# A change to a kernel

A Trainium2 kernel in Tile. Each change is traced through the code before it is run; then its result is given, and at the end why.

## The inputs

The reference program's inputs, by name, type and shape:

~~~text
x: float32 [8, 192, 64, 64]
L0_conv_w1: float32 [24, 192]
L0_conv_b1: float32 [24]
L0_conv_a1: float32 [1]
L0_conv_w2: float32 [24, 192]
L0_conv_b2: float32 [24]
L0_conv_a2: float32 [1]
L0_conv_wa: float32 [192, 192]
L0_conv_ba: float32 [192]
L0_conv_aa: float32 [1]
L1_conv_m0: float32 [192, 3, 1]
L1_conv_m1: float32 [192, 3, 3]
L1_conv_m2: float32 [192, 3, 3]
L1_conv_m3: float32 [192, 1, 3]
L1_conv_b0: float32 [192, 3, 1]
L1_conv_b1: float32 [192, 3, 1]
L1_conv_b2: float32 [192, 3, 1]
L1_conv_b3: float32 [192, 1, 1]
L1_conv_f0: float32 [192, 3, 1]
L1_conv_f1: float32 [192, 3, 1]
L1_conv_f2: float32 [192, 3, 1]
~~~

## The kernel

This version passes the check below. Parts that the changes do not touch are left out, as marked.

~~~python
from collections import deque
from contextlib import ExitStack
import concourse.bass as bass
import concourse.tile as tile
from concourse import mybir
from concourse.masks import make_identity
from concourse._compat import with_exitstack
F32 = mybir.dt.float32
AF = mybir.ActivationFunctionType
ALU = mybir.AluOpType
AX = mybir.AxisListType
PSUM = bass.MemoryType.PSUM
@with_exitstack
def kernel_body(
    ctx: ExitStack,
    tc: tile.TileContext,
    x: bass.AP,
    w1t: bass.AP,
    b1: bass.AP,
    a1: bass.AP,
    w2t: bass.AP,
    b2: bass.AP,
    a2: bass.AP,
    wat: bass.AP,
    ba: bass.AP,
    aa: bass.AP,
    m0: bass.AP,
    m1: bass.AP,
    m2: bass.AP,
    m3: bass.AP,
    c0: bass.AP,
    c1: bass.AP,
    c2: bass.AP,
    c3: bass.AP,
    f0: bass.AP,
    f1: bass.AP,
    f2: bass.AP,
    out: bass.AP,
):
    nc = tc.nc
    B, C, H, W = x.shape
    N = H * W
    CR = w1t.shape[1]
    F = 512
    NB = N // F
    NC = NB // 2
    R = C // 3
# ... lines 48 to 59 stand in the diff
    work = ctx.enter_context(tc.tile_pool(name="work", bufs=1))
    small = ctx.enter_context(tc.tile_pool(name="small", bufs=2))
    dens = ctx.enter_context(tc.tile_pool(name="dens", bufs=1))
    ps_sc = ctx.enter_context(tc.tile_pool(name="ps_sc", bufs=1, space=PSUM))
    ps_mx = ctx.enter_context(tc.tile_pool(name="ps_mx", bufs=1, space=PSUM))
    ps_b = ctx.enter_context(tc.tile_pool(name="ps_b", bufs=1, space=PSUM))
    turns = []
    for i in range(2):
        turn = ps_b.tile([128, 2, F], F32, tag=f"b{i}", name=f"b{i}")
        turns.append(turn)
    ctx.enter_context(tc.manual_schedule())
    def load(t, b, c):
        for s in range(2):
# ... lines 73 to 95 stand in the diff
    nc.vector.tensor_scalar(gs, gs, 0.25, None, ALU.mult)
    for s in range(2):
        for i in range(2):
            nc.vector.tensor_copy(gq[:, s, :, i], gs)
    slope = const.tile([128, 3], F32, name="slope")
    for i, a in enumerate((a1, a2, aa)):
        nc.scalar.dma_start(out=slope[:, i : i + 1], in_=a.partition_broadcast(128))
    nslope = const.tile([128, 3], F32, name="nslope")
    nc.vector.tensor_scalar(nslope, slope, -1.0, None, ALU.mult)
    w1r = const.tile([128, 3, 128], F32, name="w1r")
    w2r = const.tile([128, 3, 128], F32, name="w2r")
    wa_sb = const.tile([128, 3, C], F32, name="wa_sb")
    bq = const.tile([128, 2], F32, name="bq")
    bk = const.tile([128, 2], F32, name="bk")
    ba_row = const.tile([128, C], F32, name="ba_row")
    one_row = const.tile([128, 128], F32, name="one_row")
    for t in (w1r, w2r, bq, ba_row, one_row):
        nc.vector.memset(t, 0.0)
    nc.vector.memset(one_row[0:1], 1.0)
    nc.vector.memset(one_row[R : R + 1], 1.0)
    nc.vector.tensor_reduce(out=bk[:, 0:1], in_=ident[:, CR::32], axis=AX.X, op=ALU.add)
    for k in range(4):
        nc.scalar.dma_start(out=bq[32 * k : 32 * k + CR, 0:1], in_=b1.unsqueeze(1))
# ... lines 119 to 128 stand in the diff
    sa = st[:, 6 * CR : 6 * CR + 3 * C].rearrange("p (g o) -> p g o", g=3)
    sb = st[:, 6 * CR + 3 * C : 6 * CR + 4 * C]
    for s in range(2):
        p = slice(R * s, R * s + R)
        nc.scalar.dma_start(out=s1[p], in_=w1t.rearrange("(r g) o -> r g o", g=3))
        nc.scalar.dma_start(out=s2[p], in_=w2t.rearrange("(r g) o -> r g o", g=3))
        nc.scalar.dma_start(out=sa[p], in_=wat.rearrange("(r g) o -> r g o", g=3))
        nc.scalar.dma_start(out=sb[R * s : R * s + 1], in_=ba.unsqueeze(0))
    for k in range(4):
        at = slice(32 * k, 32 * k + CR)
        nc.vector.tensor_copy(w1r[:, :, at], s1)
        p = slice(R * (k % 2), R * (k % 2) + R)
        nc.vector.tensor_copy(w2r[p, :, at], s2[p])
    for g in range(3):
        nc.vector.tensor_copy(
            wa_sb[:, g, :].rearrange("p (h r) -> p h r", h=3),
            sa[:, g, :].rearrange("p (r h) -> p h r", h=3),
        )
    for s in range(2):
        p = slice(R * s, R * s + 1)
        nc.vector.tensor_copy(
            ba_row[p].rearrange("p (h r) -> p h r", h=3),
            sb[p].rearrange("p (r h) -> p h r", h=3),
        )
    negmax = const.tile([128, 4, 128], F32, name="negmax")
    nc.gpsimd.memset(negmax, 0.0)
    mm = const.tile([128, 3, 24], F32, name="mm")
    cb = const.tile([128, 3, 10], F32, name="cb")
    ff = const.tile([128, 3, 9], F32, name="ff")
    for src, dst, at, n in (
        (m0, mm, 0, 3), (m1, mm, 3, 9), (m2, mm, 12, 9), (m3, mm, 21, 3),
        (c0, cb, 0, 3), (c1, cb, 3, 3), (c2, cb, 6, 3), (c3, cb, 9, 1),
        (f0, ff, 0, 3), (f1, ff, 3, 3), (f2, ff, 6, 3),
    ):
        for s in range(2):
            nc.scalar.dma_start(
                out=dst[R * s : R * s + R, :, at : at + n],
                in_=src.rearrange("(r g) i j -> r g (i j)", g=3),
            )
    wsp = const.tile([128, 3, 24], F32, name="wsp")
    tf = const.tile([128, 3, 9], F32, name="tf")
    la = const.tile([128, 3, 3], F32, name="la")
    lb = const.tile([128, 3, 3], F32, name="lb")
    lc = const.tile([128, 3, 9], F32, name="lc")
    sp = bufs[1][:, 0:432].rearrange("p (a g n) -> p a g n", a=6, g=3)
    e = sp[:, 0]
    nc.vector.scalar_tensor_tensor(e, mm, -1.0, mm, ALU.mult, ALU.max)
    nc.scalar.activation(e, e, AF.Exp, scale=-1.0)
    d = sp[:, 1]
    nc.vector.tensor_scalar(d, e, 2.0, None, ALU.add)
    nc.vector.reciprocal(d, d)
    s = sp[:, 2]
    nc.vector.tensor_tensor(s, e, d, ALU.mult)
    z = sp[:, 3]
    nc.vector.tensor_tensor(z, s, s, ALU.mult)
    p = sp[:, 4]
    nc.vector.tensor_scalar(p, z, 1.0 / 15.0, None, ALU.mult)
    for k in (13.0, 11.0, 9.0, 7.0, 5.0, 3.0):
        nc.vector.scalar_tensor_tensor(p, p, 1.0 / k, z, ALU.add, ALU.mult)
    nc.vector.scalar_tensor_tensor(p, p, 1.0, s, ALU.add, ALU.mult)
    nc.vector.tensor_scalar(d, mm, 0.0, None, ALU.max)
    nc.vector.scalar_tensor_tensor(wsp, p, 2.0, d, ALU.mult, ALU.add)
    nc.scalar.activation(tf, ff, AF.Tanh)
    q = sp[:, 5, :, 0:3]
    nc.vector.tensor_copy(lb, cb[:, :, 3:6])
    for j in range(3):
        w1j = wsp[:, :, 3 + j : 12 : 3]
        nc.vector.tensor_tensor(
            lc[:, :, j::3], w1j, tf[:, :, j : j + 1].to_broadcast([128, 3, 3]), ALU.mult
        )
        nc.vector.tensor_tensor(
            q, w1j, cb[:, :, j : j + 1].to_broadcast([128, 3, 3]), ALU.mult
        )
        nc.vector.tensor_tensor(lb, lb, q, ALU.add)
        dst = q if j else la
        nc.vector.tensor_tensor(
            dst, w1j, wsp[:, :, j : j + 1].to_broadcast([128, 3, 3]), ALU.mult
        )
        if j:
            nc.vector.tensor_tensor(la, la, q, ALU.add)
    wx = const.tile([128, 3, 2, 3], F32, name="wx")
    bx = const.tile([128, 2, 3, 2, 3], F32, name="bx")
    nc.vector.tensor_copy(wx[:, :, 0, :], wsp[:, :, 0:3])
    nc.vector.tensor_copy(wx[:, :, 1, :], la)
    for i, k in enumerate((-0.5, 0.5)):
        nc.vector.scalar_tensor_tensor(
            bx[:, i, :, 0, :], wsp[:, :, 0:3], k, cb[:, :, 0:3], ALU.mult, ALU.add
        )
        nc.vector.scalar_tensor_tensor(bx[:, i, :, 1, :], la, k, lb, ALU.mult, ALU.add)
    due = {}
    now = [0]
    def at(t, fn, cost=0.0, act=0.0, pe=0.0):
        due.setdefault(max(t, now[0]), []).append((fn, cost, act, pe))
# ... lines 222 to 238 stand in the diff
        while i < len(todo):
            fn, cost, act, pe = todo[i]
            fn()
            credit["DVE"] += pe - cost
            credit["ACT"] += pe - act
            i += 1
        due.pop(t, None)
# ... lines 246 to 265 stand in the diff
                loads.remove((kind, fn))
                fn()
            else:
                held.add(kind)
        density_step(t, rate)
    stats = {}
    norms = {}
# ... lines 273 to 279 stand in the diff
        nm = f"{key[0]}_{key[1]}"
        cell = {}
        def first():
# ... lines 283 to 305 stand in the diff
        def root():
            sq = cell["sq"] = small.tile([128, 1], F32, tag="sq", name=f"sq_{nm}")
            nc.scalar.activation(sq, cell["ve"], AF.Sqrt)
        def fourth():
            res, ve, sq = cell["res"], cell["ve"], cell["sq"]
            rq = small.tile([128, 1], F32, tag="rq", name=f"rq_{nm}")
            nc.vector.reciprocal(rq, sq)
            nc.vector.tensor_tensor(rq, rq, ve, ALU.mult)
            nc.vector.tensor_tensor(rq, rq, sq, ALU.add)
            nc.vector.tensor_scalar(rq, rq, 0.5, None, ALU.mult)
            nc.vector.reciprocal(res[:, 1:2], rq)
            norms[key] = res
            if key[1] == 1:
                nmr = small.tile([128, 1], F32, tag="nmr", name=f"nmr_{nm}")
                nc.vector.scalar_tensor_tensor(
                    nmr, res[:, 0:1], -1.0, res[:, 1:2], ALU.mult, ALU.mult
                )
                wn = small.tile([128, 3, 2, 3], F32, tag="wn", name=f"wn_{nm}")
                nc.vector.tensor_scalar(wn, wx, res[:, 1:2], None, ALU.mult)
                bn = small.tile([128, 2, 3, 2, 3], F32, tag="bn", name=f"bn_{nm}")
                for i in range(2):
                    nc.vector.scalar_tensor_tensor(
                        bn[:, i].rearrange("p a b c -> p (a b c)"),
                        wx.rearrange("p a b c -> p (a b c)"), nmr,
                        bx[:, i].rearrange("p a b c -> p (a b c)"), ALU.mult, ALU.add,
                    )
# ... lines 332 to 344 stand in the diff
        cell = {}
        def scale():
            for k, src, n in (("q", w1r, 2), ("k", w2r, 1), ("v", wa_sb, 1)):
                d = wf[k, b] = fold.tile(
                    [128, 3, src.shape[2]], F32, tag=f"w{k}", bufs=n, name=f"w{k}_{b}"
                )
                nc.scalar.activation(d, src, AF.Copy, scale=res[:, 1:2])
# ... lines 352 to 372 stand in the diff
            pf = cell["pf"]
# ... lines 374 to 389 stand in the diff
    for i in range(NC + 2):
        v = vpool.tile([128, 2, 4, C + 1], F32, tag=f"v{i}", name=f"v{i}")
# ... lines 392 to 504 stand in the diff
        return q[:, j // 2, a : a + 128]
    def max_step(m):
        b, n, i = m // IMG, m % IMG // STEPS, m % STEPS
        if b >= B:
# ... lines 509 to 515 stand in the diff
            r = slice(32 * g, 32 * g + CR)
            u = (k // 2) * F
            nc.tensor.matmul(
                sc[:, s, :], lhsT=tile_of(qt[b, n // 2], n, j)[r], rhs=kt[b][r, u : u + F],
                start=True, stop=True,
            )
        nc.vector.tensor_reduce(
            out=rowmax[b, n][:, j, k : k + 1], in_=sc, axis=AX.XY, op=ALU.max
        )
        if i == STEPS - 1:
            max_end(b, n)
    def max_end(b, n):
        rm = small.tile([128, 4], F32, tag="rn", name=f"rn_{b}_{n}")
        nm = negmax
        cell = {}
        def collect():
            nc.vector.tensor_reduce(
                out=rm, in_=rowmax.pop((b, n)), axis=AX.X, op=ALU.max, negate=True
# ... lines 534 to 552 stand in the diff
    loaded = {}
    def scores(t):
        b, n, p = t // IMG, t % IMG // STEPS, t % STEPS
        sc = ps_sc.tile([128, 2, F], F32, tag="sc", name=f"sc_{b}_{n}_{p}")
# ... lines 557 to 565 stand in the diff
            )
        return lambda: nc.scalar.activation(e, sc, AF.Exp)
    def attend(t):
        b, n, p = t // IMG, t % IMG // STEPS, t % STEPS
# ... lines 570 to 584 stand in the diff
        a = acc.pop((b, n))
        rc = small.tile([128, 4], F32, tag="rc", name=f"rc_{b}_{n}")
        o = [
            work.tile([128, 3, 2, R], F32, tag=f"o{k}", name=f"o{k}_{b}_{n}") for k in range(2)
        ]
        cell = {}
        def invert():
            nc.vector.reciprocal(rc, a[:, :, C])
        def evacuate(k):
            for j in (k, k + 2):
                nc.scalar.activation(
                    o[k][:, :, j // 2, :], a[:, j, 0:C].rearrange("p (g r) -> p g r", g=3),
# ... lines 597 to 603 stand in the diff
                        po[:, g, k * 128 : k * 128 + 128],
                        o[k][:, g].rearrange("p s r -> p (s r)"), ident,
                    )
        u = slice((n % 4) * 256, (n % 4) * 256 + 256)
        def residual():
            xcc = xc[b, n // 4]
            nc.vector.tensor_tensor(xcc[:, :, u], xcc[:, :, u], cell["po"][:, 0:3, :], ALU.add)
            at(now[0] + 1, stat, 1.3)
        def stat():
            for g in range(3):
# ... lines 614 to 628 stand in the diff
    class Unit:
        def __init__(self, b, c, g, s):
            self.key = b, c, g, s
            self.at = {}
            self.buf = {}
            self.todo = {"DVE": deque(), "ACT": deque()}
            self.left = {"l": 6, "t": 9, "z": 1}
            self.held = {"l": 0, "t": 0, "z": 0}
            add = self.add
            for i in range(3):
                add("ACT", ("t", 0, i), [], self.tanh0, makes="t")
                add("ACT", ("l", 1, i), [], self.linear, makes="l")
            for i in range(3):
                for j in range(3):
                    add(
                        "DVE", ("mix", i, j), [("t", 0, j), ("l", 1, i)], self.mix,
                        frees=("t", 0, j) if i == 2 else None,
                    )
                add("ACT", ("t", 1, i), [("mix", i, 2)], self.tanh, makes="t")
            for i in range(3):
                add("DVE", ("gate", 1, i), [("t", 1, i)], self.gate, frees=("t", 1, i))
            for i in range(3):
                add("ACT", ("l", 2, i), [("gate", 1, 0)], self.scaled, makes="l")
                for j in (1, 2):
                    add("DVE", ("add", 2, i, j), [("gate", 1, j), ("l", 2, i)], self.more)
                add("ACT", ("t", 2, i), [("add", 2, i, 2)], self.tanh, makes="t")
            for i in range(3):
                add("DVE", ("gate", 2, i), [("t", 2, i)], self.gate, frees=("t", 2, i))
            add("ACT", ("l", 3, 0), [("gate", 2, 0)], self.scaled, makes="z")
            for j in (1, 2):
                add("DVE", ("add", 3, 0, j), [("gate", 2, j), ("l", 3, 0)], self.more)
        def add(self, eng, name, after, fn, makes=None, frees=None):
            self.todo[eng].append((name, after, fn, makes, frees))
        def name(self, k):
            return "_".join(str(i) for i in (*k, *self.key))
        def take(self, k, kind):
            self.left[kind] -= 1
            self.held[kind] += 1
            self.buf[k] = bufs.pop(0)
            if kind == "z":
                zs[self.key] = self.buf[k]
        def give(self, k):
            self.held[k[0]] -= 1
            bufs.append(self.buf[k])
        def src(self):
            b, c, g, s = self.key
            return xc[b, c][:, g, :]
        def tanh0(self, k):
            b, c, g, s = self.key
            wn, bn = norms[b, 1]
            i = k[2]
            nc.scalar.activation(
                self.buf[k], self.src(), AF.Tanh, bias=bn[:, s, g, 0, i : i + 1],
                scale=wn[:, g, 0, i : i + 1],
            )
        def linear(self, k):
            b, c, g, s = self.key
            wn, bn = norms[b, 1]
            i = k[2]
            nc.scalar.activation(
                self.buf[k], self.src(), AF.Identity, bias=bn[:, s, g, 1, i : i + 1],
                scale=wn[:, g, 1, i : i + 1],
            )
        def tanh(self, k):
            nc.scalar.activation(self.buf[k], self.buf["l", k[1], k[2]], AF.Tanh)
        def scaled(self, k):
            g = self.key[2]
            n, i = k[1], k[2]
            w = 3 + 9 * (n - 1) + 3 * i
            nc.scalar.activation(
                self.buf[k], self.buf["l", n - 1, 0], AF.Identity,
                bias=cb[:, g, 3 * n + i : 3 * n + i + 1], scale=wsp[:, g, w : w + 1],
            )
        def stt(self, dst, src, factor):
            nc.vector.scalar_tensor_tensor(dst, src, factor, dst, ALU.mult, ALU.add)
        def mix(self, k):
            g, i, j = self.key[2], k[1], k[2]
            self.stt(self.buf["l", 1, i], self.buf["t", 0, j], lc[:, g, 3 * i + j : 3 * i + j + 1])
        def gate(self, k):
            g, n, i = self.key[2], k[1], k[2]
            f = 3 * n + i
            self.stt(self.buf["l", n, i], self.buf["t", n, i], tf[:, g, f : f + 1])
        def more(self, k):
            g, n, i, j = self.key[2], *k[1:]
            w = 3 + 9 * (n - 1) + 3 * i + j
            self.stt(self.buf["l", n, i], self.buf["l", n - 1, j], wsp[:, g, w : w + 1])
# ... lines 715 to 717 left out
            if (n, j) == (3, 2):
                for q in range(3):
                    self.give(("l", 2, q))
                b, c, g, s = self.key
                if s == 1:
                    ending(b, c, g)
        def need(self):
            most = dict(self.left, t=max(0, min(self.left["t"], 1 - self.held["t"])))
            return sum(most.values())
        def step(self, eng, t, older):
            todo = self.todo[eng]
            while todo and credit[eng] > 0:
                name, after, fn, makes, frees = todo[0]
                if any(self.at.get(a, t) >= t for a in after if eng == "ACT" or a[0] in "lt"):
                    return
                if makes and len(bufs) <= sum(u.need() for u in older) + len(endings):
# ... lines 734 to 737 left out
                fn(name)
                self.at[name] = t
# ... lines 740 to 742 left out
    def density_step(t, rate):
        credit["DVE"] = min(credit["DVE"] + rate, 2 * rate)
        act = ACT_RATE if t < last else rate
# ... lines 746 to 749 left out
        while units and not units[0].todo["DVE"]:
            units.popleft()
    def density(b):
        for c in range(2):
            for g in range(3):
                for s in range(2):
                    units.append(Unit(b, c, g, s))
    endings = []
    def ending(b, c, g):
        z = [zs.pop((b, c, g, i)) for i in range(2)]
        cell = {}
        def total():
            if not bufs:
                at(now[0] + 1, total)
                return
            endings.pop()
            t = now[0]
            s = cell["s"] = bufs.pop(0)
            nc.gpsimd.tensor_tensor(s, z[0], z[1], ALU.add)
            at(t + 2, signs, 0.0, 1.1)
            at(t + 4, sigmoids, 0.0, 4.7)
            at(t + 6, size, 0.0, 1.1)
            at(t + 7, store, 1.3)
        def signs():
            s = cell["s"]
            nc.scalar.activation(s, s, AF.Sign, scale=-1.0)
            for i in range(2):
                nc.gpsimd.tensor_tensor(z[i], z[i], s, ALU.mult)
            bufs.append(s)
        def sigmoids():
            for i in range(2):
                nc.scalar.activation(z[i], z[i], AF.Sigmoid)
            nc.gpsimd.tensor_tensor(z[0], z[1], z[0], ALU.subtract)
            bufs.append(z[1])
        def size():
            nc.scalar.activation(z[0], z[0], AF.Abs)
        def store():
            x_ = xc[b, c][:, g, :]
            nc.vector.scalar_tensor_tensor(x_, z[0], 1e-6, x_, ALU.max, ALU.add)
            bufs.append(z[0])
            for i in range(2):
                k = i * N // 2 + c * 2 * F
                nc.sync.dma_start(
                    out=ov[b, :, g, k : k + 2 * F], in_=x_[R * i : R * i + R]
                )
            if g == 2:
                xc.pop((b, c))
                free["xc"] += 1
        endings.append(0)
        at(now[0] + 1, total)
    def look(b, c, t, then):
        def begin():
            visit(b, c, "st")
            for g in range(3):
                at(now[0] + 3 + 2 * g, lambda g=g: stat(g), 0.7)
        def stat(g):
            norm_stat((b, 0), 3 * c + g, xi["st", b, c][:, g, :])
            if g == 2:
# ... lines 808 to 831 stand in the diff
            seen.append(0)
            if len(seen) == NC:
# ... lines 834 to 848 stand in the diff
                t = xpool.tile([128, 3, 2, F], F32, tag="xc", name=f"xc_{b}_{c}")
                for i in range(2):
                    load(t[:, :, i, :], b, 2 * c + i)
                xc[b, c] = t.rearrange("p g a n -> p g (a n)")
                loaded[b, c] = now[0] + 4
            at(t + 64 * c + 6, lambda fetch=fetch: request("xc", fetch))
    for c in range(NC):
        if c >= 2:
            visit(0, c, "st")
        for g in range(3):
            norm_stat((0, 0), 3 * c + g, xi["st", 0, c][:, g, :])
        leave(0, c, "st")
    def settle():
        while jobs or any(k <= now[0] + 8 for k in due):
            work_off(now[0], 0.0)
            now[0] += 1
    norm_end((0, 0), 3 * NC, 0, lambda: weights(0, lambda: None))
    settle()
    for c in range(NC):
        use(0, c, "kv", now[0], 1, c == 0, 1)
        settle()
    for m in range(LEAD):
        max_step(m)
# ... lines 872 to 878 stand in the diff
    for t in range(last):
        b = t // IMG
        if t % IMG == 0:
            within(b, t)
            if b + 1 < B:
                prepare(b + 1, t)
        now[0] = t
        run = scores(t + 1) if t + 1 < last else None
        max_step(t + LEAD)
        if run:
            run()
        attend(t)
        work_off(t, RATE - 1.215)
    t = last
    while due or units or jobs or loads:
        work_off(t, RATE)
        t += 1
def kernel(**inputs):
    import numpy as _np
    import concourse.bacc as _bacc
    import concourse.tile as _tile
    from concourse import mybir as _mybir
    from concourse.bass_utils import run_bass_kernel_spmd as _run
    given = [
        ("x", inputs["x"]),
        ("w1t", inputs["L0_conv_w1"].T),
        ("b1", inputs["L0_conv_b1"]),
        ("a1", inputs["L0_conv_a1"]),
        ("w2t", inputs["L0_conv_w2"].T),
        ("b2", inputs["L0_conv_b2"]),
        ("a2", inputs["L0_conv_a2"]),
        ("wat", inputs["L0_conv_wa"].T),
        ("ba", inputs["L0_conv_ba"]),
        ("aa", inputs["L0_conv_aa"]),
    ]
    for name in ("m0", "m1", "m2", "m3", "b0", "b1", "b2", "b3", "f0", "f1", "f2"):
        given.append((f"den_{name}", inputs[f"L1_conv_{name}"]))
    nc = _bacc.Bacc("TRN2", target_bir_lowering=False, num_devices=1)
    arrays, args = {}, []
    for name, a in given:
        a = _np.ascontiguousarray(a)
        arrays[f"in_{name}_dram"] = a
        args.append(nc.dram_tensor(f"in_{name}_dram", a.shape, _mybir.dt.from_np(a.dtype), kind="ExternalInput").ap())
    shape, dtype = (inputs["x"].shape, "float32")
    dt = _mybir.dt.from_np(_np.dtype(dtype))
    args.append(nc.dram_tensor("out_0_dram", shape, dt, kind="ExternalOutput").ap())
# ... lines 925 to 928 left out
~~~

## The check

Each version is built for the chip and then run in the instruction-level simulator with its race detector on. The run must end, and the outputs must be finite and agree with the reference within bounds. A version can fail by a data race, a semaphore race, a deadlock, NaN or inf, wrong values, a read of memory that it has not written, or a refusal by the build. The simulator fills memory that was never written with NaN and refuses most reads of bytes that still belong to an earlier tile. Tile gives a tile its slot at its first write; tiles of one tag take their slots in the order in which the code first writes them, while other ready work may be reordered; a deadlock over slots is found when the kernel is built. The race detector takes semaphore waits and drains, with what follows from them, as order. Queue order serves between TensorE's matmuls and transposes, except in the row-tile case below; on another engine it does not order a compute instruction's write after an earlier compute instruction's read, whatever the distance. It also counts as data races, when nothing orders them, two engines on one PSUM bank and 32-partition quadrant, reads included; two matmuls from different row tiles of one tiling mode into one bank and quadrant; and two Pool instructions in which different Q7 cores both read or both write the same 16 partitions, the cores being counted from each operand's start partition. A wait on an engine's compute instruction covers its earlier compute instructions. Most reads of SBUF or PSUM bytes last written under another tensor's name are refused, padding included.

## Change 1, to the kernel above

~~~diff
--- before.py
+++ after.py
@@ -48,12 +48,13 @@
     STEPS = 16
     IMG = NB * STEPS
     LEAD = STEPS + 6
+    ORDER = (0, 2, 1, 3)
     last = B * IMG
     xv = x.rearrange("b (r g) y z -> b r g (y z)", g=3)
     ov = out.rearrange("b (r g) y z -> b r g (y z)", g=3)
     const = ctx.enter_context(tc.tile_pool(name="const", bufs=1))
     xpool = ctx.enter_context(tc.tile_pool(name="xpool", bufs=3))
-    xin = ctx.enter_context(tc.tile_pool(name="xin", bufs=2))
+    xin = ctx.enter_context(tc.tile_pool(name="xin", bufs=1))
     vpool = ctx.enter_context(tc.tile_pool(name="vpool", bufs=1))
     fold = ctx.enter_context(tc.tile_pool(name="fold", bufs=1))
     kpool = ctx.enter_context(tc.tile_pool(name="kpool", bufs=2))
@@ -73,23 +74,30 @@
             at = s * N // 2 + c * F
             nc.sync.dma_start(out=t[R * s : R * s + R], in_=xv[b, :, :, at : at + F])
     xi = {}
+    spare = []
+    for i in range(2):
+        t = xin.tile([128, 3, F], F32, tag=f"xi{i}", name=f"xi{i}")
+        spare.append(t)
     free = {"xi": 2, "xc": 3}
     def visit(b, c, what):
         free["xi"] -= 1
-        t = xin.tile([128, 3, F], F32, tag="xi", name=f"xi_{what}_{b}_{c}")
+        t = xi[what, b, c] = spare.pop(0)
         load(t, b, c)
-        xi[what, b, c] = t
     def leave(b, c, what):
         free["xi"] += 1
-        xi.pop((what, b, c))
+        spare.append(xi.pop((what, b, c)))
     visit(0, 0, "st")
     visit(0, 1, "st")
+    bufs = []
+    for i in range(17):
+        buf = dens.tile([128, 2 * F], F32, tag=f"d{i}", name=f"d{i}")
+        bufs.append(buf)
     ident = const.tile([128, 128], F32, name="ident")
     make_identity(nc, ident)
     gavg = const.tile([128, 128], F32, name="gavg")
     gq = gavg.rearrange("p (s a b) -> p s a b", s=2, b=2)
     idq = ident.rearrange("p (s a b) -> p s a b", s=2, b=2)
-    gs = const.tile([128, R // 2], F32, name="gs")
+    gs = bufs[2][:, 0 : R // 2]
     nc.vector.tensor_tensor(gs, idq[:, 0, :, 0], idq[:, 0, :, 1], ALU.add)
     nc.vector.tensor_tensor(gs, gs, idq[:, 1, :, 0], ALU.add)
     nc.vector.tensor_tensor(gs, gs, idq[:, 1, :, 1], ALU.add)
@@ -119,10 +127,6 @@
         nc.scalar.dma_start(out=bk[32 * k : 32 * k + CR, 0:1], in_=b2.unsqueeze(1))
     for t in (bq, bk):
         nc.vector.tensor_scalar(t[:, 1:2], t[:, 0:1], -1.0, None, ALU.mult)
-    bufs = []
-    for i in range(17):
-        buf = dens.tile([128, 2 * F], F32, tag=f"d{i}", name=f"d{i}")
-        bufs.append(buf)
     st = bufs[0]
     s1 = st[:, 0 : 3 * CR].rearrange("p (g o) -> p g o", g=3)
     s2 = st[:, 3 * CR : 6 * CR].rearrange("p (g o) -> p g o", g=3)
@@ -222,17 +226,45 @@
     credit = {"DVE": 0.0, "ACT": 0.0}
     units = deque()
     jobs = []
-    guest = [0]
+    guest = [0, 0]
     stream = [False]
     loads = deque()
-    def job(parts, rank=3):
-        hold = max(p[0] + p[5] for p in parts)
-        jobs.append((rank, hold, parts))
+    def job(make, hold, rank=3, banks=1, cols=0):
+        jobs.append((rank, make, hold, banks, cols))
         jobs.sort(key=lambda j: j[0])
     def misc():
         return turns[(now[0] // STEPS + 1) % 2]
-    def request(kind, fn):
-        loads.append((kind, fn))
+    scratch = []
+    for k, cols in (("a", F), ("b", 2 * C)):
+        pair = []
+        for i in range(2):
+            u = work.tile([128, cols], F32, tag=f"pr{k}{i}", name=f"pr{k}{i}")
+            pair.append(u)
+        scratch.append(pair)
+    ready = [0, 0]
+    def start_job(t):
+        p = t % STEPS
+        for n, (rank, make, hold, banks, cols) in enumerate(jobs):
+            if stream[0] and (p < 3 or p + hold >= STEPS):
+                continue
+            at_ = [i for i in range(2) if guest[i] <= t]
+            if len(at_) < banks:
+                continue
+            k = [i for i in (1, 0) if ready[i] <= t and scratch[i][0].shape[1] >= cols]
+            if cols and not k:
+                continue
+            del jobs[n]
+            pm = misc()
+            for i in at_[:banks]:
+                guest[i] = t + hold + 1
+            if cols:
+                ready[k[0]] = t + 2
+            parts = make(pm if banks == 2 else pm[:, at_[0], :], scratch[k[0]] if cols else None)
+            for i, fn, cost, act, pe in parts:
+                at(t + i, fn, cost, act, pe)
+            return
+    def request(kind, fn, first=False):
+        (loads.appendleft if first else loads.append)((kind, fn))
     def run_due(t):
         todo = due.get(t, [])
         i = 0
@@ -246,20 +278,8 @@
     def work_off(t, rate):
         now[0] = t
         run_due(t)
-        while jobs and guest[0] <= t:
-            p = t % STEPS
-            fits = [
-                k for k, (_, hold, _) in enumerate(jobs)
-                if not stream[0] or (p >= 4 and p + hold < STEPS)
-            ]
-            if not fits:
-                break
-            _, hold, parts = jobs[fits[0]]
-            del jobs[fits[0]]
-            guest[0] = t + hold
-            for k, fn, cost, act, pe, _ in parts:
-                at(t + k, fn, cost, act, pe)
-            run_due(t)
+        start_job(t)
+        run_due(t)
         held = set()
         for kind, fn in list(loads):
             if free[kind] > 0 and kind not in held:
@@ -273,7 +293,7 @@
     def norm_stat(key, k, src):
         if key not in stats:
             stats[key] = small.tile(
-                [128, 24, 6], F32, tag="st", bufs=3, name=f"st_{key[0]}_{key[1]}"
+                [128, 24, 6], F32, tag="st", bufs=2, name=f"st_{key[0]}_{key[1]}"
             )
         nc.vector.bn_stats(stats[key][:, k, :], src)
     def norm_end(key, n, t, then=None):
@@ -283,23 +303,23 @@
             mv = cell["mv"] = small.tile([128, 2], F32, tag="mv", name=f"mv_{nm}")
             nc.vector.bn_aggr(mv, stats.pop(key)[:, 0:n, :])
         def mean():
-            pm = cell["pm"] = misc()
-            nc.tensor.matmul(pm[:, 0, 0:2], lhsT=gavg, rhs=cell["mv"], start=True, stop=True)
+            pm = cell["pm"]
+            nc.tensor.matmul(pm[:, 0:2], lhsT=gavg, rhs=cell["mv"], start=True, stop=True)
         def second():
             mv, pm = cell["mv"], cell["pm"]
             res = cell["res"] = small.tile([128, 2], F32, tag="nrm", bufs=4, name=f"nrm_{nm}")
-            nc.vector.tensor_copy(res, pm[:, 0, 0:2])
+            nc.vector.tensor_copy(res, pm[:, 0:2])
             dv = cell["dv"] = small.tile([128, 2], F32, tag="dv", name=f"dv_{nm}")
             nc.vector.tensor_tensor(dv[:, 0:1], mv[:, 0:1], res[:, 0:1], ALU.subtract)
             nc.vector.tensor_tensor(dv[:, 0:1], dv[:, 0:1], dv[:, 0:1], ALU.mult)
             nc.vector.tensor_copy(dv[:, 1:2], dv[:, 0:1])
         def variance():
             pm = cell["pm"]
-            nc.tensor.matmul(pm[:, 1, 0:2], lhsT=gavg, rhs=cell["dv"], start=True, stop=True)
+            nc.tensor.matmul(pm[:, 2:4], lhsT=gavg, rhs=cell["dv"], start=True, stop=True)
         def third():
             res, pm = cell["res"], cell["pm"]
             ve = cell["ve"] = small.tile([128, 1], F32, tag="ve", name=f"ve_{nm}")
-            nc.vector.tensor_tensor(ve, res[:, 1:2], pm[:, 1, 0:1], ALU.add)
+            nc.vector.tensor_tensor(ve, res[:, 1:2], pm[:, 2:3], ALU.add)
             nc.vector.tensor_scalar(ve, ve, 1e-5, None, ALU.add)
             at(now[0] + 1, root, 0.0, 2.8)
             at(now[0] + 2, fourth, 1.5)
@@ -332,13 +352,14 @@
                 norms[key] = wn, bn
             if then:
                 then()
-        def begin():
-            job([
-                (0, mean, 0.0, 0.0, 0.4, 0), (1, second, 0.8, 0.0, 0.0, 0),
-                (2, variance, 0.0, 0.0, 0.4, 0), (3, third, 0.4, 0.0, 0.0, 1),
-            ], 1 if key[1] else 3)
+        def make(pm, _):
+            cell["pm"] = pm
+            return [
+                (0, mean, 0.0, 0.0, 0.4), (1, second, 0.8, 0.0, 0.0),
+                (2, variance, 0.0, 0.0, 0.4), (3, third, 0.4, 0.0, 0.0),
+            ]
         at(t, first, 0.4)
-        at(t + 1, begin)
+        at(t + 1, lambda: job(make, 3, 1 if key[1] else 3))
     wf = {}
     def weights(b, then):
         res = norms[b, 0]
@@ -352,21 +373,21 @@
             mb = cell["mb"] = fold.tile([128, 128], F32, tag="mb", name=f"mb_{b}")
             nc.vector.tensor_copy(mb, res[:, 0:1].to_broadcast([128, 128]))
         def products():
-            pf = cell["pf"] = misc()
+            pf = cell["pf"]
             p = slice(0, R)
             for g in range(3):
                 nc.tensor.matmul(
-                    pf[:, 0, 0:2], lhsT=wf["q", b][p, g, :], rhs=res[p, 0:2],
+                    pf[:, 0:2], lhsT=wf["q", b][p, g, :], rhs=res[p, 0:2],
                     start=g == 0, stop=g == 2,
                 )
             for g in range(3):
                 nc.tensor.matmul(
-                    pf[:, 0, 2:4], lhsT=wf["k", b][:, g, :], rhs=res[:, 0:2],
+                    pf[:, 2:4], lhsT=wf["k", b][:, g, :], rhs=res[:, 0:2],
                     start=g == 0, stop=g == 2,
                 )
             for g in range(3):
                 nc.tensor.matmul(
-                    pf[:, 1, 0:C], lhsT=cell["mb"][p], rhs=wf["v", b][p, g, :],
+                    pf[:, 4 : 4 + C], lhsT=cell["mb"][p], rhs=wf["v", b][p, g, :],
                     start=g == 0, stop=g == 2,
                 )
         def offsets():
@@ -374,16 +395,17 @@
             for k, src, at_, n in (("bq", bq, 0, 2), ("bk", bk, 2, 1)):
                 d = wf[k, b] = fold.tile([128, 2], F32, tag=k, bufs=n, name=f"{k}_{b}")
                 nc.vector.tensor_tensor(
-                    d[:, 0:1], src[:, 0:1], pf[:, 0, at_ : at_ + 1], ALU.subtract
+                    d[:, 0:1], src[:, 0:1], pf[:, at_ : at_ + 1], ALU.subtract
                 )
                 nc.vector.tensor_scalar(d[:, 1:2], d[:, 0:1], -1.0, None, ALU.mult)
             d = wf["ba", b] = fold.tile([128, C], F32, tag="ba", name=f"ba_{b}")
-            nc.vector.tensor_tensor(d, ba_row, pf[:, 1, 0:C], ALU.subtract)
+            nc.vector.tensor_tensor(d, ba_row, pf[:, 4 : 4 + C], ALU.subtract)
             then()
         at(now[0] + 1, scale, 0.3, 2.0)
-        at(now[0] + 3, lambda: job([
-            (0, products, 0.0, 0.0, 2.0, 0), (1, offsets, 1.0, 0.0, 0.0, 1),
-        ]))
+        def make(pf, _):
+            cell["pf"] = pf
+            return [(0, products, 0.0, 0.0, 2.0), (1, offsets, 1.0, 0.0, 0.0)]
+        at(now[0] + 3, lambda: job(make, 1))
     kt = {}
     vt = {}
     vtiles = []
@@ -392,113 +414,80 @@
         nc.gpsimd.memset(v[:, :, :, C : C + 1], 1.0)
         vtiles.append(v)
     qt = {}
-    def prelu(dst, src, nm, bias, nslope):
-        n = 1
-        for k in src.shape[1:]:
-            n *= k
-        parts = []
+    def prelu(dst, src, bias, nslope, u):
         def first():
-            for i in range(2):
-                u = work.tile([128, 768], F32, tag=f"pr{i}", name=f"pr{i}_{nm}")
-                parts.append(u)
-            for u, sign, k in zip(parts, (1.0, -1.0), (0, 1)):
-                u = u[bias[1], 0:n] if bias else u[:, 0:n]
-                if len(src.shape) == 3:
-                    u = u.rearrange("p (a n) -> p a n", a=src.shape[1])
-                if bias:
-                    nc.scalar.activation(
-                        u, src, AF.Relu, bias=bias[0][bias[1], k : k + 1], scale=sign
-                    )
-                else:
-                    nc.scalar.activation(u, src, AF.Relu, scale=sign)
+            for i, sign in enumerate((1.0, -1.0)):
+                b_ = bias[:, i : i + 1] if bias is not None else 0.0
+                nc.scalar.activation(u[i], src, AF.Relu, bias=b_, scale=sign)
         def last():
-            for i, d in enumerate(dst):
-                m = n // len(dst)
-                a, c_ = (
-                    u[bias[1] if bias else slice(0, 128), m * i : m * i + m] for u in parts
-                )
-                if len(d.shape) == 3:
-                    a, c_ = (u.rearrange("p (a n) -> p a n", a=d.shape[1]) for u in (a, c_))
-                nc.vector.scalar_tensor_tensor(d, c_, nslope, a, ALU.mult, ALU.add)
+            nc.vector.scalar_tensor_tensor(dst, u[1], nslope, u[0], ALU.mult, ALU.add)
         return first, last
-    def keys(b, c, what, done=None):
+    H = F // 2
+    def keys(b, c, h, what, done=None):
         t = xi[what, b, c]
-        cell = {}
-        def begin():
+        def make(pk, u):
             if b not in kt:
                 kt[b] = kpool.tile([128, N // 4], F32, tag="k", name=f"k_{b}")
-            pk = misc()
             for g in range(3):
                 nc.tensor.matmul(
-                    pk[:, 0, :], lhsT=wf["k", b][:, g, :], rhs=t[:, g, :], start=g == 0, stop=g == 2
+                    pk[:, 0:H], lhsT=wf["k", b][:, g, :], rhs=t[:, g, h * H : h * H + H],
+                    start=g == 0, stop=g == 2,
                 )
-            p = slice(64 * (c % 2), 64 * (c % 2) + 64)
-            u = (c // 2) * F
-            cell["first"], cell["last"] = prelu(
-                [kt[b][p, u : u + F]], pk[p, 0, :], f"k_{b}_{c}", (wf["bk", b], p), nslope[p, 1:2]
-            )
             if done:
                 done()
-        job([
-            (0, begin, 0.0, 0.0, 2.6, 0), (1, lambda: cell["first"](), 0.0, 1.4, 0.0, 0),
-            (2, lambda: cell["last"](), 0.75, 0.0, 0.0, -1),
-        ])
-    def queries(b, c, what, done=None):
+            p = slice(64 * (c % 2), 64 * (c % 2) + 64)
+            at_ = (c // 2) * F + h * H
+            first, last = prelu(
+                kt[b][p, at_ : at_ + H], pk[p, 0:H], wf["bk", b][p], nslope[p, 1:2],
+                [x[p, 0:H] for x in u],
+            )
+            return [(0, lambda: None, 0.0, 0.0, 1.3), (1, first, 0.0, 0.9, 0.0), (2, last, 0.45, 0.0, 0.0)]
+        job(make, 1, cols=H)
+    def queries(b, c, h, what, done=None):
         t = xi[what, b, c]
-        every = slice(0, 128)
-        cell = {}
-        def begin():
-            q = qt[b, c] = work.tile([128, 2, F], F32, tag="q", bufs=2, name=f"q_{b}_{c}")
-            pq = cell["pq"] = misc()
+        def make(pq, u):
+            if (b, c) not in qt:
+                qt[b, c] = work.tile([128, 2, F], F32, tag="q", bufs=2, name=f"q_{b}_{c}")
+            pq = pq.rearrange("p (s n) -> p s n", s=2)
             for g in range(3):
                 for s in range(2):
                     p = slice(R * s, R * s + R)
                     nc.tensor.matmul(
-                        pq[:, s, :], lhsT=wf["q", b][p, g, :], rhs=t[p, g, :],
-                        start=g == 0, stop=g == 2,
+                        pq[:, s, :], lhsT=wf["q", b][p, g, :], rhs=t[p, g, h * H : h * H + H],
+                        start=g == 0 and s == 0, stop=g == 2, skip_group_check=True,
                     )
-            for s in range(2):
-                half(s)
             if done:
                 done()
-        def half(s):
-            cell[s] = prelu(
-                [qt[b, c][:, s, :]], cell["pq"][:, s, :], f"q_{b}_{c}_{s}", (wf["bq", b], every),
-                nslope[:, 0:1],
-            )
-        job([
-            (0, begin, 0.0, 0.0, 2.6, 0), (1, lambda: cell[0][0](), 0.0, 1.4, 0.0, 0),
-            (2, lambda: cell[0][1](), 0.75, 0.0, 0.0, 0),
-            (2, lambda: cell[1][0](), 0.0, 1.4, 0.0, 0),
-            (3, lambda: cell[1][1](), 0.75, 0.0, 0.0, -1),
-        ], 2)
-    def values(b, c, i, what, done=None):
+            first, last = prelu(
+                qt[b, c][:, :, h * H : h * H + H], pq, wf["bq", b], nslope[:, 0:1],
+                [x[:, 0:F].rearrange("p (s n) -> p s n", s=2) for x in u],
+            )
+            return [(0, lambda: None, 0.0, 0.0, 1.3), (1, first, 0.0, 1.4, 0.0), (2, last, 0.75, 0.0, 0.0)]
+        job(make, 1, 2, cols=F)
+    def values(b, c, k, what, done=None):
         t = xi[what, b, c]
-        cell = {}
-        def begin():
-            v = vt[b, c] = vtiles[(NC * b + c) % len(vtiles)]
-            pv = misc()
-            for j in range(2):
-                k = 2 * i + j
-                for g in range(4):
-                    for s in range(2):
-                        p = slice(R * s, R * s + R)
-                        nc.tensor.matmul(
-                            pv[:, s, j * C : j * C + C],
-                            lhsT=t[p, g, k * 128 : k * 128 + 128] if g < 3 else one_row[p],
-                            rhs=wf["v", b][p, g, :] if g < 3 else wf["ba", b][p],
-                            start=g == 0, stop=g == 3,
-                        )
-            cell["first"], cell["last"] = prelu(
-                [v[:, s, 2 * i : 2 * i + 2, 0:C] for s in range(2)],
-                pv[:, :, 0 : 2 * C], f"v_{b}_{c}_{i}", None, nslope[:, 2:3],
-            )
+        def make(pv, u):
+            if (b, c) not in vt:
+                vt[b, c] = vtiles.pop(0)
+            v = vt[b, c]
+            pv = pv[:, 0 : 2 * C].rearrange("p (s n) -> p s n", s=2)
+            for g in range(4):
+                for s in range(2):
+                    p = slice(R * s, R * s + R)
+                    nc.tensor.matmul(
+                        pv[:, s, :],
+                        lhsT=t[p, g, k * 128 : k * 128 + 128] if g < 3 else one_row[p],
+                        rhs=wf["v", b][p, g, :] if g < 3 else wf["ba", b][p],
+                        start=g == 0 and s == 0, stop=g == 3, skip_group_check=True,
+                    )
             if done:
                 done()
-        job([
-            (0, begin, 0.0, 0.0, 2.8, 0), (1, lambda: cell["first"](), 0.0, 1.62, 0.0, 0),
-            (2, lambda: cell["last"](), 1.2, 0.0, 0.0, -1),
-        ])
+            first, last = prelu(
+                v[:, :, k, 0:C], pv, None, nslope[:, 2:3],
+                [x[:, 0 : 2 * C].rearrange("p (s n) -> p s n", s=2) for x in u],
+            )
+            return [(0, lambda: None, 0.0, 0.0, 1.4), (1, first, 0.0, 1.1, 0.0), (2, last, 0.62, 0.0, 0.0)]
+        job(make, 1, cols=2 * C)
     rowmax = {}
     def tile_of(q, n, j):
         a = (n % 2) * 256 + (j % 2) * 128
@@ -509,7 +498,9 @@
             return
         if i == 0:
             rowmax[b, n] = small.tile([128, 4, 4], F32, tag="rm", bufs=3, name=f"rm_{b}_{n}")
-        j, k = divmod(i, 4)
+        odd = (m - LEAD) % STEPS < STEPS // 2
+        j, k = divmod((i - (LEAD + (0 if odd else 8))) % STEPS, 2)
+        k = 2 * k + odd
         sc = ps_mx.tile([128, 2, F], F32, tag="mx", name=f"mx_{b}_{n}_{i}")
         for s in range(2):
             g = 2 * (k % 2) + s
@@ -534,19 +525,20 @@
             )
             nc.vector.tensor_copy(nm[:, :, CR::32], rm.unsqueeze(2).to_broadcast([128, 4, 4]))
         def turn():
-            pt = cell["pt"] = misc()
+            pt = cell["pt"]
             for t in range(4):
-                nc.tensor.transpose(pt[:, 0, t * 128 : (t + 1) * 128], nm[:, t, :], ident)
+                nc.tensor.transpose(pt[:, t * 128 : (t + 1) * 128], nm[:, t, :], ident)
         def add():
             u = (n % 2) * 256
             q = qt[b, n // 2][:, :, u : u + 256]
             nc.vector.tensor_tensor(
-                q, q, cell["pt"][:, 0, :].rearrange("p (s t) -> p s t", s=2), ALU.add
-            )
-        def begin():
-            job([(0, turn, 0.0, 0.0, 0.8, 0), (1, add, 0.7, 0.0, 0.0, 1)], 0)
+                q, q, cell["pt"].rearrange("p (s t) -> p s t", s=2), ALU.add
+            )
+        def make(pt, _):
+            cell["pt"] = pt
+            return [(0, turn, 0.0, 0.0, 0.8), (1, add, 0.7, 0.0, 0.0)]
         at(now[0], collect, 0.4)
-        at(now[0] + 1, begin)
+        at(now[0] + 1, lambda: job(make, 2, 0))
     ex = {}
     acc = {}
     xc = {}
@@ -557,9 +549,9 @@
         e = ex[t] = work.tile([128, 2, F], F32, tag="e", bufs=2, name=f"e_{b}_{n}_{p}")
         u = (n % 2) * 256
         for s in range(2):
-            g = 2 * (p % 2) + s
+            g = 2 * (p // 8) + s
             r = slice(32 * g, 32 * g + CR + 1)
-            k = (p // 2) * 128
+            k = (p % 8) * 128
             nc.tensor.matmul(
                 sc[:, s, :], lhsT=kt[b][r, k : k + 128], rhs=qt[b, n // 2][r, :, u : u + 256],
                 start=True, stop=True,
@@ -570,15 +562,17 @@
         if p == 0:
             acc[b, n] = turns[(b * NB + n) % 2].rearrange("p a (j c) -> p (a j) c", j=2)
         a, e = acc[b, n], ex.pop(t)
-        v = vt[b, 2 * (p // 8) + p % 2]
+        v = vt[b, ORDER[p // 4]]
         for s in range(2):
             for j in range(4):
                 nc.tensor.matmul(
                     a[:, j, 0 : C + 1], lhsT=e[:, s, j * 128 : j * 128 + 128],
-                    rhs=v[:, s, p // 2 % 4, :],
+                    rhs=v[:, s, p % 4, :],
                     start=p == 0 and s == 0 and j % 2 == 0, stop=p == STEPS - 1 and s == 1,
                     skip_group_check=True,
                 )
+        if n == NB - 1 and p % 4 == 3:
+            vtiles.append(v)
         if p == STEPS - 1:
             finish(b, n, t)
     def finish(b, n, t):
@@ -597,7 +591,7 @@
                     AF.Copy, scale=rc[:, j : j + 1],
                 )
         def turn():
-            po = cell["po"] = misc().rearrange("p a (j c) -> p (a j) c", j=2)
+            po = cell["po"]
             for k in range(2):
                 for g in range(3):
                     nc.tensor.transpose(
@@ -614,15 +608,18 @@
                 norm_stat((b, 1), 3 * n + g, xc[b, n // 4][:, g, u])
             if n == NB - 1:
                 norm_end((b, 1), 3 * NB, now[0] + 1, lambda: density(b))
+        def make(po, _):
+            cell["po"] = po.rearrange("p a (j c) -> p (a j) c", j=2)
+            return [(0, turn, 0.0, 0.0, 1.3), (1, residual, 1.0, 0.0, 0.0)]
         def begin():
             if now[0] >= loaded.get((b, n // 4), 2 * last):
-                job([(0, turn, 0.0, 0.0, 1.3, 0), (1, residual, 1.0, 0.0, 0.0, 1)], 1)
+                job(make, 2, 1, 2)
             else:
                 at(now[0] + 1, begin)
         at(t + 1, invert, 0.2)
         for k in range(2):
             at(t + 2 + k, lambda k=k: evacuate(k), 0.0, 0.85)
-        at(t + 5, begin)
+        at(t + 4, begin)
     ACT_RATE = 2.9
     COST = {"DVE": 1.22, "ACT": 1.23, "TANH": 1.05}
     zs = {}
@@ -808,24 +805,25 @@
                 leave(b, c, "st")
                 then()
         at(t, lambda: request("xi", begin))
-    def use(b, c, what, t, k, q, v):
-        left = [k + q + 2 * v]
+    def use(b, c, what, t, k, q, v, after=0):
+        left = [2 * k + 2 * q + 4 * v]
         def done():
             left[0] -= 1
             if not left[0]:
                 leave(b, c, what)
         def begin():
             visit(b, c, what)
-            at(now[0] + 4, work)
+            at(max(now[0] + 4, after), work)
         def work():
-            if k:
-                keys(b, c, what, done)
-            if q:
-                queries(b, c, what, done)
+            for h in range(2):
+                if q:
+                    queries(b, c, h, what, done)
+                if k:
+                    keys(b, c, h, what, done)
             if v:
-                for i in range(2):
+                for i in range(4):
                     values(b, c, i, what, done)
-        at(t, lambda: request("xi", begin))
+        at(t, lambda: request("xi", begin, what == "q"))
     def prepare(b, t):
         seen = []
         def then():
@@ -834,15 +832,18 @@
                 norm_end((b, 0), 3 * NC, now[0] + 1, lambda: weights(b, normed))
         def normed():
             for c in range(NC):
-                use(b, c, "kv", max(now[0], t + 56 + 12 * c), 1, 0, c < 2)
-            use(b, 0, "q", t + 97, 0, 1, 0)
+                use(b, c, "k", max(now[0], t + 44 + 6 * c), 1, 0, 0)
+            for i in range(2):
+                use(b, ORDER[i], "v", max(now[0], t + 70 + 10 * i), 0, 0, 1)
+            use(b, 0, "q", t + 93, 0, 1, 0, t + 97)
         for c in range(NC):
-            look(b, c, t + 4 + 12 * c, then)
-        for c in (2, 3):
-            use(b, c, "v", t + 112 + 6 * (c - 2), 0, 0, 1)
+            look(b, c, t + 2 + 8 * c, then)
+        for i in (2, 3):
+            use(b, ORDER[i], "v", t + 100 + 4 * i, 0, 0, 1, t + 108 + 4 * i)
+        use(b, 1, "q", t + 120, 0, 1, 0, t + IMG)
     def within(b, t):
-        for c in range(1, NC):
-            use(b, c, "q", t + 32 * (c - 1), 0, 1, 0)
+        for c in range(2 if b else 1, NC):
+            use(b, c, "q", t + 32 * (c - 1) - 6, 0, 1, 0, t + 32 * (c - 1))
         for c in range(2):
             def fetch(c=c):
                 free["xc"] -= 1
@@ -872,7 +873,8 @@
         settle()
     assert not due and not loads
     now[0] = 0
-    guest[0] = 0
+    guest[:] = 0, 0
+    ready[:] = 0, 0
     stream[0] = True
     RATE = 4.15
     scores(0)()
~~~

### Trace

1. Hunks in order.
   - `ORDER` is added. `xin` goes to bufs=1 with two permanent tiles, `xi0` and `xi1`, passed round through `spare`.
   - `bufs` is created earlier, and `gs` becomes a view of `bufs[2]`.
   - The job queue now hands out PSUM banks singly: `guest` per bank, `ready` per scratch pair, tags `pra0/1` and `prb0/1`.
   - The `st` tag drops to 2 slots. Norm and weight products use one bank.
   - `keys`, `queries` and `values` are cut into halves or quarters, one bank each. `vtiles` becomes a free list.
   - `max_step` changes its (j, k) order. `scores` and `attend` change their key order.
   - Finish jobs start at t+4. `use`, `prepare` and `within` get new times.

2. Sizes. `R = C // 3` with `slice(R * s, R * s + R)` for two s filling 128 partitions gives R=64 and C=192. `kt` has N/4 columns and `k = (p % 8) * 128` covers 1024 of them, so N=4096, NB=8, NC=4, IMG=128, LEAD=22.

3. Does `spare.pop(0)` ever find an empty list? `visit` decrements `free["xi"]` and pops; `leave` increments and appends. Both start at two, and `work_off` starts a load only if `free[kind] > 0`. The two opening visits take both tiles. Any extra visit would come through `visit(0, c, "st")` for c=2 and 3, after `leave` of c=0 and 1. Count and list agree.

4. Is `gs` in `bufs[2]` written before it is read? The add into `gs` from `idq` is the first write, the later adds read it, and the `gq` copies read it. `st` is `bufs[0]` and `sp` is `bufs[1]`, so neither overlaps. Later density use writes the same tile under the same name. Closed.

5. Do the new key order and value order match? Chunk c sits in groups 2*(c%2)+s at columns (c//2)*512. `scores` uses group `2 * (p // 8) + s` and column `(p % 8) * 128`. For p=0 this is chunk 0; for p=4, column 512 of groups 0,1, chunk 2; for p=8, chunk 1; for p=15, chunk 3, block 3. `ORDER[p // 4]` gives 0, 2, 1, 3, and `p % 4` gives the block. They match.

6. Does `max_step` still cover all sixteen (j, k) pairs? With i-22 reduced modulo 16, values 0 to 7 are odd and give j=v//2, k in {1, 3}. The other eight subtract 8 more and give k in {0, 2}. i=0 gives (1, 0) and i=15 gives v=9, so (0, 2). All sixteen columns of `rowmax` are written before `max_end`.

7. Are half-built query tiles read too soon? For c=2 of image 0, work runs at t=32. Jobs need p>=3, so t=35, where the finish job of rank 1 takes both banks and sets `guest` to 38. Half 0 then runs at 38 with its last write at 40; half 1 starts at 40, because only scratch pair a has 512 columns, and ends at 42. `max_step(64)` runs at t=42 with n=4, which reads columns 0 to 255 only, that is half 0. Half 1 is needed from n=5. The order holds.

8. Does `vtiles.pop(0)` run dry? Six tiles exist and image 0 takes four. `ORDER[0]` and `ORDER[1]` of the next image take two near t=70 and 80. The third is not worked before 116, and `attend` appends at t=115; the fourth not before 120, with an append at 119. The list is not empty.

9. Does a guest bank collide with the attention accumulator? `misc()` is the other turn. Jobs are kept to p>=3 and p+hold<16; the evacuations run at p=1 and p=2. Within a bank, a one-bank job sets `guest` to t+2 after a read at t+1. Scratch is free at t+2, after `last` in `run_due(t+2)`. These close.

10. What shares a single bank inside one job? `keys` uses full 128-row operands, so it has one row tile. `queries` now does `pq = pq.rearrange("p (s n) -> p s n", s=2)` on a one-bank argument, `pm[:, at_[0], :]`, because `banks` defaults to 1. s=0 covers columns 0 to 255 and s=1 columns 256 to 511, all in one 2 KiB bank.

11. The operands there are `lhsT=wf["q", b][p, g, :]` and `rhs=t[p, g, ...]` with `p = slice(R * s, R * s + R)`. For s=0 they start at partition 0, for s=1 at partition 64, each of 64 rows. The Trainium skill (TensorE) takes the row tile from the start partition of the SBUF operands, so these are two row tiles of one 64-row mode. The output has 128 partitions in both, so all four quadrants coincide. The issue order is g=0 s=0, g=0 s=1, g=1 s=0, and so on, six matmuls alternating row tiles.

12. Was that so before? The old code wrote `pq[:, s, :]` of a `[128, 2, F]` tile, F=512 fp32 being one whole bank, so s chose the bank. The old `values` likewise wrote `pv[:, s, ...]`. The new `values` reshapes `pv[:, 0 : 2 * C]`, 384 columns of one bank, with `lhsT=t[p, g, ...]` at partitions 0 and 64 again.

13. Does anything order the pair? The only PE order is the queue. The Trainium skill (PSUM) says different row tiles may not access one bank at the same time, and software must keep them apart; two such writes raise a collision or give wrong sums. No other engine's instruction stands between the matmuls to force a wait, and Tile leaves two TensorE instructions at queue order. `skip_group_check=True` concerns accumulation groups, and `start=g == 0 and s == 0` handles the written bits, not concurrency. The check names this case as a data race.

14. Is the path always taken? The setup loop calls `use(0, c, "kv", now[0], 1, c == 0, 1)`, so `queries` runs for c=0 and `values` for every c before the main loop. It does not depend on timing.

15. Does the build stop it earlier? Scratch grows from 6144 to 7168 bytes per partition, while one `st` slot (576) and `gs` (128) go. The growth is about 320 bytes. The new views have legal shapes: `dst` [128, 2, 256] against [128, 2, 256], and `v[:, :, k, 0:C]` against [128, 2, 192].

16. Forecast: the scheduling, reordering and free lists traced above hold. The certain fault is in `queries` and `values`, where row tiles at 0 and 64 write one bank and the same quadrants with only queue order between them. The race detector should report a data race among the TensorE writes, first in the setup jobs.

Verdict before the run: it fails with a data race (chance of passing: 4 in 100).

### Result

The version failed with a data race.

~~~text
PsumBankConflict: PSUM bank conflict (core 0): PE WRITE(b1_92) and the earlier PE WRITE(b1_92) both use PSUM bank 6, partitions 0-31, and nothing orders them: the earlier instruction is PE instruction #12 and engine PE is only synchronized with PE instructions through #11. PSUM collision: two Tensor Engine matmuls from different row tiles (stationary operands at SBUF partitions 0 and 64, tiling mode 64x128) write the same PSUM bank quadrant (partitions 0-127 and 0-127) without ordering. The PE array runs different row tiles of one tiling mode concurrently; on trn2 this is NRT error 1004 (PSUM_COLLISION) at 4 or more fp32 columns per matmul and silently wrong sums at 1-2 columns.
Prior Instruction I-338 :  PE Matmult wait:S[DVE_49]>=98 out=[dt.float32@b1_92_set:[[1024, 128], [1, 256]]] in=[dt.float32@xi0_95_set:[[1536, 64], [1, 256]], dt.float32@wq_0_310_set:[[384, 64], [1, 128]]] start_tensor_calc=True stop_tensor_calc=False tile_size=(64, 128) tile_position=(0, 0) 
Current Instruction I-339 :  PE Matmult wait:S[DMAHW2_49]>=112 out=[dt.float32@b1_92_set+256:[[1024, 128], [1, 256]]] in=[dt.float32@xi0_95_set+98304:[[1536, 64], [1, 256]], dt.float32@wq_0_310_set+24576:[[384, 64], [1, 128]]] start_tensor_calc=False stop_tensor_calc=False tile_size=(64, 128) tile_position=(64, 0) 
~~~

## Trying a fix

Steps 10 to 13 found it: I-338 and I-339 are the g=0 matmuls of `queries` for s=0 and s=1, row tiles 0 and 64, writing columns 0 and 256 of `b1_92`, bank 6. Each single-bank job must carry one s; step 12's `values` needs that too.

~~~diff
--- before.py
+++ after.py
@@ -444,46 +444,47 @@
             return [(0, lambda: None, 0.0, 0.0, 1.3), (1, first, 0.0, 0.9, 0.0), (2, last, 0.45, 0.0, 0.0)]
         job(make, 1, cols=H)
-    def queries(b, c, h, what, done=None):
+    def queries(b, c, s, what, done=None):
         t = xi[what, b, c]
         def make(pq, u):
             if (b, c) not in qt:
                 qt[b, c] = work.tile([128, 2, F], F32, tag="q", bufs=2, name=f"q_{b}_{c}")
-            pq = pq.rearrange("p (s n) -> p s n", s=2)
+            p = slice(R * s, R * s + R)
             for g in range(3):
-                for s in range(2):
-                    p = slice(R * s, R * s + R)
+                nc.tensor.matmul(
+                    pq, lhsT=wf["q", b][p, g, :], rhs=t[p, g, :],
+                    start=g == 0, stop=g == 2,
+                )
+            if done:
+                done()
+            first, last = prelu(
+                qt[b, c][:, s, :], pq, wf["bq", b], nslope[:, 0:1],
+                [x[:, 0:F] for x in u],
+            )
+            return [(0, lambda: None, 0.0, 0.0, 1.3), (1, first, 0.0, 1.4, 0.0), (2, last, 0.75, 0.0, 0.0)]
+        job(make, 1, 2, cols=F)
+    def values(b, c, i, what, done=None):
+        t = xi[what, b, c]
+        s = i % 2
+        k0 = 2 * (i // 2)
+        def make(pv, u):
+            if (b, c) not in vt:
+                vt[b, c] = vtiles.pop(0)
+            v = vt[b, c]
+            pv = pv[:, 0 : 2 * C].rearrange("p (j n) -> p j n", j=2)
+            p = slice(R * s, R * s + R)
+            for j in range(2):
+                k = k0 + j
+                for g in range(4):
                     nc.tensor.matmul(
-                        pq[:, s, :], lhsT=wf["q", b][p, g, :], rhs=t[p, g, h * H : h * H + H],
-                        start=g == 0 and s == 0, stop=g == 2, skip_group_check=True,
+                        pv[:, j, :],
+                        lhsT=t[p, g, k * 128 : k * 128 + 128] if g < 3 else one_row[p],
+                        rhs=wf["v", b][p, g, :] if g < 3 else wf["ba", b][p],
+                        start=g == 0, stop=g == 3,
                     )
             if done:
                 done()
             first, last = prelu(
-                qt[b, c][:, :, h * H : h * H + H], pq, wf["bq", b], nslope[:, 0:1],
-                [x[:, 0:F].rearrange("p (s n) -> p s n", s=2) for x in u],
-            )
-            return [(0, lambda: None, 0.0, 0.0, 1.3), (1, first, 0.0, 1.4, 0.0), (2, last, 0.75, 0.0, 0.0)]
-        job(make, 1, 2, cols=F)
-    def values(b, c, k, what, done=None):
-        t = xi[what, b, c]
-        def make(pv, u):
-            if (b, c) not in vt:
-                vt[b, c] = vtiles.pop(0)
-            v = vt[b, c]
-            pv = pv[:, 0 : 2 * C].rearrange("p (s n) -> p s n", s=2)
-            for g in range(4):
-                for s in range(2):
-                    p = slice(R * s, R * s + R)
-                    nc.tensor.matmul(
-                        pv[:, s, :],
-                        lhsT=t[p, g, k * 128 : k * 128 + 128] if g < 3 else one_row[p],
-                        rhs=wf["v", b][p, g, :] if g < 3 else wf["ba", b][p],
-                        start=g == 0 and s == 0, stop=g == 3, skip_group_check=True,
-                    )
-            if done:
-                done()
-            first, last = prelu(
-                v[:, :, k, 0:C], pv, None, nslope[:, 2:3],
-                [x[:, 0 : 2 * C].rearrange("p (s n) -> p s n", s=2) for x in u],
+                v[:, s, k0 : k0 + 2, 0:C], pv, None, nslope[:, 2:3],
+                [x[:, 0 : 2 * C].rearrange("p (j n) -> p j n", j=2) for x in u],
             )
             return [(0, lambda: None, 0.0, 0.0, 1.4), (1, first, 0.0, 1.1, 0.0), (2, last, 0.62, 0.0, 0.0)]
~~~

Each job now writes its bank from one row tile, and a later job there waits for the ScalarE reads. Job counts, banks and scratch stay. The new risk is a deadline: both query jobs now feed each n. For c=2 they end at 40 and 42; `max_step` first reads s=0 at 42 and, with j=2, s=1 at 44. Values still have four jobs per chunk. A fault hidden behind this one remains possible. Chance of passing: 80 in 100.

The patched version passed the check.

The run confirms that one s to a job clears the race; the patched version was not run on a chip. The patch cures the fault. It gives up the column halves of `queries`, so each n now needs both jobs, where with the halves an even n needed half 0 alone; the first read at 42 still needs only the s=0 job. "Each single-bank job must carry one s" is too strong: a wait between the matmuls of the two row tiles would also order them. A job with `banks=2`, with s choosing the bank, would keep them apart as well. The `values` hunk was not run alone.

## Why change 1 failed

The deciding rule is in the message and in the Trainium skill (PSUM): matmuls from different row tiles of one tiling mode may not write one bank and quadrant at the same time, and the queue does not keep them apart. Before the change s selected the bank of a `[128, 2, F]` tile, which protected both functions. The fault is real on the chip: at 256 columns both sources give error 1004.

The trace in hindsight. The forecast was right, by the right cause. Steps 10 to 13 decided it, and step 14 correctly placed it in the setup jobs.

Step 9 is false in part: "a one-bank job sets `guest` to t+2 after a read at t+1". `guest[i] = t + hold + 1` gives t+2 only for hold 1. The `norm_end` job has hold 3 and sets t+4, with its last read at t+3; the `max_end` job has hold 2 and sets t+3. Its conclusion still stands.

The patched version keeps the free lists, key order and job scheduler of steps 3 to 6, 8 and 9, so in the simulator those doubts are settled. It splits `queries` by s and no longer by columns, so the column halves of step 7 were not tested by it. The matching `values` fault was not reached in the failing run, so that code's own race was never reported.

To carry over. When matmul outputs that sat in separate PSUM banks are packed into one, check the start partitions of the stationary and moving operands: matmuls from different row tiles of one tiling mode, such as 64-row operands at partitions 0 and 64, need a wait between them where they write one bank and quadrant, because queue order does not keep them apart.
